# A change to a kernel

A Trainium2 kernel in raw Bass. Each change is traced through the code before it is run; then its result is given, and at the end why.

## The inputs

The reference program's inputs, by name, type and shape:

~~~text
x: float32 [4, 512, 128]
ctx_1024: float32 [4, 32, 128]
mask_BxSxS2_bf1: bool [4, 512, 32]
mask_BxS2_bf1: bool [4, 32]
mask_BxS2_ff1: float32 [4, 32]
L0_xattn_qkv_w: float32 [384, 128]
L0_xattn_qkv_b: float32 [384]
L0_xattn_sa_out_w: float32 [128, 128]
L0_xattn_sa_out_b: float32 [128]
L0_xattn_in_proj_w: float32 [384, 128]
L0_xattn_in_proj_b: float32 [384]
L0_xattn_mha_out_w: float32 [128, 128]
L0_xattn_mha_out_b: float32 [128]
L0_xattn_lin1_w: float32 [512, 128]
L0_xattn_lin1_b: float32 [512]
L0_xattn_lin2_w: float32 [128, 512]
L0_xattn_lin2_b: float32 [128]
L0_xattn_ln1_g: float32 [128]
L0_xattn_ln1_b: float32 [128]
L0_xattn_ln2_g: float32 [128]
L0_xattn_ln2_b: float32 [128]
L0_xattn_ln3_g: float32 [128]
L0_xattn_ln3_b: float32 [128]
L0_ffn_w_switch: float32 [128, 8]
L0_ffn_b_switch: float32 [8]
L0_ffn_w1: float32 [8, 128, 512]
L0_ffn_b1: float32 [8, 512]
L0_ffn_w2: float32 [8, 512, 128]
L0_ffn_b2: float32 [8, 128]
L1_xattn_Wq: float32 [128, 128]
L1_xattn_Wkv: float32 [128, 256]
L1_xattn_Wo: float32 [128, 128]
L1_ffn_slot_query: float32 [1, 16, 128]
L1_ffn_d_Wq: float32 [128, 128]
L1_ffn_d_Wk: float32 [128, 128]
L1_ffn_d_Wv: float32 [128, 128]
L1_ffn_d_Wo: float32 [128, 128]
L1_ffn_d_bq: float32 [128]
L1_ffn_d_bk: float32 [128]
L1_ffn_d_bv: float32 [128]
L1_ffn_d_bo: float32 [128]
L1_ffn_c_Wq: float32 [128, 128]
L1_ffn_c_Wk: float32 [128, 128]
L1_ffn_c_Wv: float32 [128, 128]
L1_ffn_c_Wo: float32 [128, 128]
L1_ffn_c_bq: float32 [128]
L1_ffn_c_bk: float32 [128]
L1_ffn_c_bv: float32 [128]
L1_ffn_c_bo: float32 [128]
L1_ffn_e_ln_g: float32 [16, 128]
L1_ffn_e_ln_b: float32 [16, 128]
L1_ffn_e_W1: float32 [16, 128, 512]
L1_ffn_e_b1: float32 [16, 512]
L1_ffn_e_Wg: float32 [16, 128, 512]
L1_ffn_e_bg: float32 [16, 512]
L1_ffn_e_W2: float32 [16, 512, 128]
L1_ffn_e_b2: float32 [16, 128]
L2_xattn_Wq: float32 [64, 128]
L2_xattn_Wk: float32 [64, 128]
L2_xattn_Wv: float32 [64, 128]
L2_xattn_Wout: float32 [128, 64]
L2_ffn_w_g: float32 [128, 8]
L2_ffn_c_fc: float32 [8, 128, 512]
L2_ffn_c_proj: float32 [8, 512, 128]
L3_xattn_wq: float32 [128, 128]
L3_xattn_bq: float32 [128]
L3_xattn_wk: float32 [128, 128]
L3_xattn_bk: float32 [128]
L3_xattn_wv: float32 [128, 128]
L3_xattn_bv: float32 [128]
L3_xattn_wo: float32 [128, 128]
L3_xattn_bo: float32 [128]
L3_ffn_router_w: float32 [8, 128]
L3_ffn_w1: float32 [8, 128, 256]
L3_ffn_b1: float32 [8, 256]
L3_ffn_w2: float32 [8, 256, 128]
L3_ffn_b2: float32 [8, 128]
~~~

## The kernel

This version passes the check below. Parts that the changes do not touch are left out, as marked.

~~~python
from contextlib import ExitStack
import numpy as np
import concourse.bass as bass
from concourse import mybir
ALU = mybir.AluOpType
ACT = mybir.ActivationFunctionType
AX = mybir.AxisListType
F32 = mybir.dt.float32
BF16 = mybir.dt.bfloat16
F32R = mybir.dt.float32r
U8 = mybir.dt.uint8
U32 = mybir.dt.uint32
P = 128
B = 4
S = 512
D = 128
NK = 32
C = S // P
E = 8
SE = 16
SLOTS = 16
EPS = 1e-5
CAP0 = int(0.5 * B * S / E)
# ... lines 24 to 29 stand in the diff
    "L1": dict(H=2, nk=NK, dh=64, scale=64 ** -0.5),
    "CB": dict(H=16, nk=SLOTS, dh=8, scale=8 ** -0.5),
    "L2": dict(H=1, nk=NK, dh=64, scale=64 ** -0.5),
    "L3": dict(H=16, nk=NK, dh=8, scale=8 ** -0.5),
}
for _a in ATT.values():
# ... lines 36 to 43 left out
BY_DIM = ("L0", "CB", "L3")
def attention(n):
    a = ATT[n]
    return ([("score", n, u) for u in range(a["nu"])] + [("maxima", n)]
            + [("prob", n, g) for g in range(0, a["G"], a["at_once"])] + [("mix", n)])
def folded(n):
    return [("fscore", n), ("fsoft", n), ("turn", "soft", ATT[n]["H"], None, None), ("fout", n)]
# ... lines 51 to 57 stand in the diff
        ("stats", "out", "r"), ("scale", "x3"), ("gain",), ("stats", "x3", "x"), ("scale", "xs"),
        ("turn", "xs", D, None, None), ("router", "wr0"),
        ("choose", "m0"), ("count", "m0"), ("place", "m0")]
SEQ1 = [("stats", "m0", "x"), ("scale", "xn"), ("turn", "xn", D, None, None), *folded("L1"),
        ("stats", "out2", "x"), ("scale", "xn"), ("turn", "xn", D, None, "CB"), ("project", "Dk"), ("values",),
        ("dscore", 0), ("dscore", 1), ("dturn", 0), ("dturn", 1), ("daverage",)]
SEQ2 = [("project", "CBq"), *attention("CB"), ("out", "CBo"),
        ("stats", "out", "x"), ("scale", "xn"), ("turn", "xn", D, None, None), *folded("L2"),
        ("stats", "out2", "x"), ("scale", "xs"), ("turn", "xs", D, None, None), ("router", "wr2"),
        ("choose", "m2"), ("count", "m2"), ("place", "m2")]
SEQ3 = [("stats", "m2", "x"), ("scale", "xn"), ("turn", "xn", D, None, "L3"), ("project", "L3q"), *attention("L3"),
        ("out", "L3o"), ("stats", "out", "x"), ("scale", "xn"), ("turn", "xn", D, None, None), ("router", "wr3")]
# ... lines 70 to 72 left out
WHOLE_TURN = sum(q[0] == "turn" for q in SEQ0 + SEQ1 + SEQ2) - 1
LAST_TURN = sum(q[0] == "turn" for q in SEQ0 + SEQ1 + SEQ2 + SEQ3) - 1
TURNS_TO_SLOTS = sum(q[0] == "turn" for q in SEQ0 + SEQ1)
def wavefront(make, seq):
    stages = [make[name](*how) if name in make else None for name, *how in seq]
# ... lines 78 to 81 left out
SQUARES = [("L0v", 128), ("L0so", 128), ("L0q", 128), ("L0k", 128), ("L0mv", 128), ("L0o", 128),
# ... lines 83 to 85 left out
           ("L3q", 128), ("L3k", 128), ("L3v", 128), ("L3o", 128),
           ("Dq", 128), ("Dk", 128), ("Dv", 128), ("Do", 128),
# ... lines 88 to 124 left out
def constants():
# ... lines 126 to 131 left out
    out[:, slice(*CON_AT["base0"])] = CAP0 * np.arange(E) - 1 - SKIP
    out[:, slice(*CON_AT["base2"])] = CAP2 * np.arange(E) - 1 - SKIP
# ... lines 134 to 152 left out
def build(nc, ins, out):
    ctx = ExitStack()
    with ctx:
        def sb(name, shape, dt=F32):
            return ctx.enter_context(nc.sbuf_tensor(name, shape, dt))
        def under(name, shape):
            with nc.sbuf_tensor(name, shape, F32R) as t:
                return t
# ... lines 161 to 169 stand in the diff
        xT = sb("xT", [P, B, S])
        qTR = under("qTR", [P, B, S])
        qT = sb("qT", [P, B, S])
# ... lines 173 to 197 left out
        NL0, NL2 = B * ATT["L0"]["R"], B * NK
# ... lines 199 to 202 left out
        for n in ("L0", "CB"):
# ... lines 204 to 213 left out
        w1_high = {"m2": ring_r[:, :, :].rearrange("p a b -> p (a b)")[:, 0:E * 512].rearrange("p (e n) -> p e n", e=E),
                   "m3": moe_r[:, E // 2:E // 2 + E // 4, :].rearrange("p a (c n) -> p (a c) n", c=4)}
        w1_low = {"m2": moe_r[:, :, 0:512],
# ... lines 217 to 223 left out
        mv = sb("mv", [P, B * C, 2])
        rstd = sb("rstd", [P, B * C])
        half = sb("half", [P, C])
# ... lines 227 to 255 left out
        zero = sb("zero", [P, D + 1])
        drop = sb("drop", [P, B * C])
        gateT = r_[:, 0:P]
# ... lines 259 to 272 left out
        hTm = xn[:, 0:8, :].rearrange("p a b -> p (a b)")[:, 0:QK * QT]
# ... lines 274 to 276 left out
        xgT = flat[:, 1290:2570].rearrange("p (g n) -> p g n", g=2)
        xg_high = bigR[:, :, :, :].rearrange("p a b n -> p (a b n)")[:, 1290:2570].rearrange("p (g n) -> p g n", g=2)
        xg_low = xTR[:, :, :].rearrange("p a b -> p (a b)")[:, 0:1280].rearrange("p (g n) -> p g n", g=2)
# ... lines 280 to 287 stand in the diff
        ld_vo = sem("ld_vo")
        ld_w = sem("ld_w")
        ld_w2 = sem("ld_w2")
# ... lines 291 to 298 left out
        zeroed, cleared = sem("zeroed"), sem("cleared")
        idx_ready, sent = sem("idx_ready"), sem("sent")
        g_ld = [sem("g_ld0"), sem("g_ld1")]
# ... lines 302 to 309 left out
        dve_chain, pool_chain = sem("dve_chain"), sem("pool_chain")
        negs, masks, minus_half, res_ready = sem("negs"), sem("masks"), sem("minus_half"), sem("res_ready")
        var_ready, rstd_ready = tile_sems("var_ready"), tile_sems("rstd_ready")
# ... lines 313 to 346 left out
        def bc(ap, shape, axes):
            for i in axes:
                ap = ap.unsqueeze(i)
            return ap.to_broadcast(shape)
        units0 = {"m0": 0, "whole": 4 * E, "m2": 4 * E + C * B}
        done0 = {"m0": 0, "whole": E, "m2": E + B}
        cols = lambda c: slice(P * c, P * c + P)
        KV = {"L0": 0, "CB": 1, "L3": 2}
# ... lines 355 to 366 left out
        PLACED = {"m0": dict(cap=CAP0, eg=4, ranks=1, whole=0), "m2": dict(cap=CAP2, eg=1, ranks=2, whole=1)}
        for a in PLACED.values():
            a["nb"] = a["cap"] // P
            a["n"] = E - a["whole"]
            a["steps"] = a["cap"] // P
            a["groups"] = a["n"] // a["eg"]
            a["gb"] = a["nb"] * a["eg"]
            a["pieces"] = 1 if a["cap"] <= 512 else 2
            a["N"] = a["cap"] // a["pieces"]
# ... lines 376 to 385 left out
        whole_y = xn
        def stores(name, experts):
            before = 0 if name == "m0" else 16 * PLACED["m0"]["nb"] * E // 2
            return before + 16 * PLACED[name]["nb"] * experts
        @block.sync
        def _(sp):
# ... lines 392 to 394 left out
            sp.dma_start(sq[:, SQ_AT["L0q"][0]:SQ_AT["L0o"][1]], ins["sq"][:, SQ_AT["L0q"][0]:SQ_AT["L0o"][1]]).then_inc(ld_w, 16)
            sp.dma_start(row[:, ROW_1:], ins["row"][:, ROW_1:].to_broadcast([P, ROW_N - ROW_1])).then_inc(ld_r, 16)
            sp.dma_start(neg_in, ins["neg"]).then_inc(ld_r, 16)
            sp.dma_start(sq[:, SQ_AT["L0o"][1]:], ins["sq"][:, SQ_AT["L0o"][1]:]).then_inc(ld_w2, 16)
            sp.dma_start(wout2[:, :], ins["wout2"]).then_inc(ld_w2, 16)
            moe_load(sp, "m0", moe_w, 512, ld_m0)
# ... lines 401 to 407 stand in the diff
            sp.dma_start(mask2[:, :, :], ins["mask2"].to_broadcast([P, B * NK]).rearrange("p (b k) -> p b k", b=B)).then_inc(ld_s, 16)
            sp.dma_start(mask3[:, :, :], ins["mask3"].to_broadcast([P, B * NK]).rearrange("p (b k) -> p b k", b=B)).then_inc(ld_s, 16)
            sp.dma_start(mask3c[:, :], ins["mask3c"]).then_inc(ld_s, 16)
# ... lines 411 to 424 left out
            def placed_traffic(name, k):
                a = PLACED[name]
                g0 = 0 if name == "m0" else PLACED["m0"]["groups"]
                sp.wait_ge(sent, 16 * B * C * (1 if name == "m0" else 3))
                for g in range(a["groups"]):
                    if g >= 2:
# ... lines 431 to 437 stand in the diff
                    for q in range(a["ranks"]):
                        rows = slice(q * B * S + t * S, q * B * S + (t + 1) * S)
                        sp.dma_start(yg[:, q, C * t:C * t + C, :], res_d[name][rows, :].rearrange("(c p) d -> p c d", p=P)).then_inc(back[t], 16)
            for q in range(RING):
                slot_load(q)
            placed_traffic("m0", 0)
# ... lines 444 to 452 left out
            moe_load(sp, "m2", moe_w, 512, ld_m2)
            placed_traffic("m2", 1)
# ... lines 455 to 460 left out
        def _(pe):
            mm = nc.tensor.matmul
            n = dict(turn=0, proj=0, smax=0, att=0, blk=0, g=0, h=0, normed=0, after_average=0, mix=0)
            source = {"xn": xn, "xs": xs}
            wq = {"L0q": W("L0q"), "Dk": W("Dk"), "CBq": W("CBq"), "L3q": W("L3q")}
            wout = {"L0so": W("L0v"), "L0o": W("L0o"), "CBo": W("CBo"), "L3o": W("L3o")}
            wr = {k: W(k) for k in ("wr0", "wr2", "wr3")}
            def turn(src, width, affine, fold):
                k = n["turn"]
                n["turn"] += 1
# ... lines 471 to 486 left out
            def project(name):
                k = n["turn"] - 1
                n["proj"] += 1
                w = wq[name]
                width = w.shape[1]
                def stage(t):
                    pe.wait_ge(xT_ready, 4 * k + t + 1)
                    mm(ps[2 * t + 1][0:width, :], w, xT[:, t, :], start=True, stop=True).then_inc(proj_mm, 1)
                return stage
            def out_tokens(name):
                w = wout[name]
                width = w.shape[0]
                k = n["turn"] - 1
                mixed_k = n["mix"] - 1
# ... lines 501 to 511 left out
            def up(f):
                k, blk = n["turn"] - 1, n["blk"]
                n["blk"] += 1
                def stage(t):
                    if f == 0:
                        pe.wait_ge(xT_ready, 4 * k + t + 1)
                        pe.wait_ge(ld_w2, 32)
                    if f >= 2:
                        pe.wait_ge(blk_sb[t], blk - 1)
                    mm(ps[2 * t + 1 - f % 2][:, :], W("L0l1")[:, cols(f)], xT[:, t, :], start=True, stop=True).then_inc(blk_mm[t], 1)
# ... lines 522 to 524 left out
                def stage(t):
                    pe.wait_ge(blk_sb[t], blk)
                    for c in range(C):
                        for f in range(4):
                            last = mm(ps[2 * t + 1][:, cols(c)], big[:, f, t, cols(c)], W("L0l2")[:, cols(f)], start=f == 0, stop=f == 3)
                    last.then_inc(out_mm, 1)
                return stage
            def score(name, u):
# ... lines 533 to 536 left out
                def stage(t):
# ... lines 538 to 545 left out
                    for i in range(cpu):
                        o = ps[2 * t + u % 2][:, i * R:(i + 1) * R]
                        if name == "L3":
                            mm(o, row0_r[:, :].to_broadcast([P, P]), bc(m3r[:, t, :], [P, H, NK], [1]), start=True, stop=False)
# ... lines 550 to 552 left out
            def maxima(name):
                H, smax = ATT[name]["H"], n["smax"]
                def stage(t):
                    pe.wait_ge(s_max[t], smax)
                    for c in range(C):
                        last = nc.tensor.transpose(ps[2 * t][0:H, cols(c)], mx[:, C * t + c, 0:H], ident)
                    last.then_inc(m_turned, 1)
                n["att"] += 1
                return stage
            def prob(name, g0):
# ... lines 563 to 566 left out
                rows = PD // a["G"]
# ... lines 568 to 581 left out
            def mix(name):
# ... lines 583 to 603 left out
                def stage(t):
                    pe.wait_ge(xT_ready, 4 * k + t + 1)
                    pe.wait_ge(f_sb, 2)
                    for q in range(C):
                        c = 2 * (q % 2) + q // 2 if name == "L1" else q
                        last = mm(ps[2 * t + 1][:, R * q:R * (q + 1)], xT[:, t, cols(c)], KF[name][:, t, :], start=True, stop=True)
                    last.then_inc(s_mm[t], 1)
# ... lines 611 to 625 left out
            def router(name):
                k = n["turn"] - 1
                def stage(t):
                    pe.wait_ge(xT_ready, 4 * k + t + 1)
                    for c in range(C):
                        last = mm(ps[2 * t + 1][:, c * E:(c + 1) * E], xT[:, t, cols(c)], wr[name], start=True, stop=True)
                    last.then_inc(lg_mm, 1)
                return stage
            def values():
                k = n["turn"] - 1
                def stage(t):
                    pe.wait_ge(xT_ready, 4 * k + t + 1)
                    for c in range(C):
                        last = mm(ps[2 * t][:, cols(c)], xT[:, t, cols(c)], W("Dv"), start=True, stop=True)
                    last.then_inc(dv_mm, 1)
                return stage
            def dscore(g):
                proj = n["proj"] - 1
                def stage(t):
                    if g == 0:
                        pe.wait_ge(proj_ready, 4 * proj + t + 1)
                    else:
                        pe.wait_ge(dv_sb, t + 1)
                    mm(ps[2 * t + 1 - g][:, :], qblk[:, 8 * g:8 * g + 8, :].rearrange("p h s -> p (h s)"), qT[:, t, :],
                       start=True, stop=True).then_inc(blk_mm[t], 1)
                n["blk"] += 1
                return stage
            def dturn(g):
                def stage(t):
                    pe.wait_ge(dnorm[t], g + 1)
                    for c in range(C):
                        last = nc.tensor.transpose(ps[2 * t + 1 - g][:, cols(c)], big[:, g, t, cols(c)], ident)
                    last.then_inc(dp_mm[t], 1)
                return stage
            def daverage():
                def stage(t):
                    pe.wait_ge(dp_sb[t], 2)
                    o = ps[2 * t][:, 0:2 * P]
                    for c in range(C):
                        last = mm(o, r[:, C * t + c, :], probs_T(t, c), start=c == 0, stop=c == C - 1)
                    last.then_inc(da_mm, 1)
                return stage
            def scale(where):
# ... lines 669 to 681 left out
            def fuse():
                def stage(t):
                    if t == 0:
                        pe.wait_ge(ld_vo, 16)
                        pe.wait_ge(ld_c, 32)
                        mm(ps[7][:, 0:D], W("L0v"), W("L0so"), start=True, stop=True)
                        mm(ps[7][:, D:2 * D], V("L0bv").to_broadcast([P, P]), W("L0so"), start=True, stop=True).then_inc(fuse_mm, 1)
                return stage
            def keys():
                def stage(t):
                    if t == 0:
                        pe.wait_ge(ld_w, 16)
                        pe.wait_ge(fused, 2)
                        prepare("L0", keys_in)
                return stage
            make = dict(turn=turn, project=project, fuse=fuse, keys=keys, out=out_tokens, up=up, down=down, score=score, maxima=maxima, prob=prob,
                        mix=mix, fscore=fscore, fsoft=fsoft, fout=fout, router=router, values=values, dscore=dscore, dturn=dturn,
                        daverage=daverage, count=count, scale=scale)
            def prepare(name, keys):
# ... lines 701 to 704 left out
                mm(ps[kb_][0:a["PD"], 0:B * a["nk"]], W(name + "k"), keys, start=True, stop=True).then_inc(k_mm, 1)
# ... lines 706 to 772 left out
            def placed(name, k, loaded, bias, prepares):
# ... lines 774 to 778 left out
                pe.wait_ge(idx_ready, B if name == "m0" else 2 * B + 1)
# ... lines 780 to 787 left out
                pe.wait_ge(sent, 16 * (B * C if name == "m0" else 3 * B * C))
# ... lines 789 to 793 left out
                def turn_group(g):
                    done = sum(1 for q in range(g + 1) if q % 2 == g % 2) + sum(1 for q in range(g0) if q % 2 == g % 2)
                    pe.wait_ge(g_ld[g % 2], 16 * done)
# ... lines 797 to 918 left out
            wavefront(make, SEQ0)
            placed("m0", 0, ld_m0, b2m0, [])
            pe.wait_ge(back[0], 16)
            keep_busy(ps[2], BUSY)
            wavefront(make, SEQ1)
            slot_experts()
            wavefront(make, SEQ2)
            placed("m2", 1, ld_m2, None, ["L3"])
            pe.wait_ge(back[0], 16 * 3)
            keep_busy(ps[2], BUSY)
            wavefront(make, SEQ3)
            mixture(w3, 256, ld_m3, b2_blocks)
        @block.scalar
        def _(act):
            A = nc.scalar.activation
            n = dict(turn=0, proj=0, blk=0, h=0, moe=0, norm=0, scale=0, smax=0, soft=0)
            def turn(src, width, affine, fold):
                k = n["turn"]
                n["turn"] += 1
                def stage(t):
                    act.wait_ge(turned, 4 * k + t + 1)
                    if affine:
                        A(xT[:, t, :], ps[2 * t][:, :], ACT.Identity, bias=V("b" + affine), scale=V("g" + affine)).then_inc(xT_ready, 1)
# ... lines 942 to 948 left out
            def project(name):
                k = n["proj"]
                n["proj"] += 1
                bias = {"L0q": "L0bq", "Dk": "Dbk", "CBq": "CBbq", "L3q": "L3bq"}.get(name)
                def stage(t):
                    act.wait_ge(proj_mm, 4 * k + t + 1)
                    A(qT[:, t, :], ps[2 * t + 1][:, :], ACT.Identity, bias=V(bias) if bias else 0.0).then_inc(proj_ready, 1)
                    if name in ("L0q", "CBq", "L3q"):
                        A(qR[:, t, :], ps[2 * t + 1][:, :], ACT.Identity,
                          bias=V(bias) if bias else 0.0).then_inc(qR_ready, 1)
                return stage
            def prob(name, g0):
# ... lines 961 to 964 left out
                def stage(t):
                    if name == "L3":
                        act.wait_ge(masks, 1)
                    bias = m3c[:, t:t + 1] if name == "L3" else 0.0
                    for g in range(g0, g0 + m):
                        act.wait_ge(blk_mm[t], blk + g - g0 + 1)
                        A(big[0:RB, g, t, :], ps[2 * t + 1 - g % 2][0:RB, :], ACT.Exp, bias=bias, scale=a["scale"]).then_inc(blk_sb[t], 1)
                return stage
            def fsoft(name):
                smax, f = n["smax"], n["soft"]
                n["soft"] += 1
                def stage(t):
                    act.wait_ge(s_max[t], smax)
                    A(soft(name, t), soft(name, t), ACT.Exp, scale=ATT[name]["scale"]).then_inc(f_exp, 1)
# ... lines 979 to 981 left out
            def up(f):
                blk = n["blk"]
                n["blk"] += 1
                def stage(t):
                    act.wait_ge(blk_mm[t], blk + 1)
                    A(big[:, f, t, :], ps[2 * t + 1 - f % 2][:, :], ACT.Relu, bias=V("L0bl1", f)).then_inc(blk_sb[t], 1)
                return stage
            def dscore(g):
                blk = n["blk"]
                n["blk"] += 1
                def stage(t):
                    act.wait_ge(dmax[t], g + 1)
                    A(big[:, g, t, :], ps[2 * t + 1 - g][:, :], ACT.Exp, bias=dm[:, t, g:g + 1],
                      scale=ATT["CB"]["scale"], accum_out=dsum[:, t, g:g + 1]).then_inc(blk_sb[t], 1)
                return stage
            def dturn(g):
                def stage(t):
                    act.wait_ge(dp_mm[t], g + 1)
                    A(big[:, 2 + g, t, :], ps[2 * t + 1 - g][:, :], ACT.Identity).then_inc(dp_sb[t], 1)
                return stage
            def stats(added, dst):
                n["norm"] += 1
                return None
            def scale(where):
                k, norm = n["scale"], n["norm"]
                n["scale"] += 1
                src = r if norm in (2, 3, NORM_X3) else x
                dst = {"xn": xn, "xs": xs, "x3": xn}[where]
                def stage(t):
                    act.wait_ge(nm_ready, 4 * k + t + 1)
                    if norm == NORM_X3 + 1 and t < B - 1:
                        act.wait_ge(var_ready[t + 1], norm)
                    for c in range(C * t + C - ACT_SHARE, C * t + C):
                        last = A(dst[:, c, 0:D], src[:, c, :], ACT.Identity, bias=negmean[:, c:c + 1], scale=rstd[:, c:c + 1])
                    last.then_inc(tok_act, 1)
                return stage
            def round_keys(name):
# ... lines 1019 to 1031 stand in the diff
                n["moe"] += 1
            def whole_high():
                for t in range(B):
# ... lines 1035 to 1044 left out
            def placed(name, k, fn, bias):
                a = PLACED[name]
                for i in range(a["n"]):
                    e = i + a["whole"]
                    if i >= 2 or name == "m2":
                        act.wait_ge(gy_mm, done0[name] + (a["steps"] * (i - 1) if i else -1))
                    if name == "m2" and i == 1:
# ... lines 1052 to 1077 left out
            A(early[:, :], half[:, 0:1], ACT.Identity)
            act.wait_ge(ld_c, 32)
            wavefront(make, SEQ0)
            placed("m0", 0, ACT.Relu, "m0b1")
            wavefront(make, SEQ1)
# ... lines 1083 to 1087 left out
            wavefront(make, SEQ2)
# ... lines 1089 to 1091 left out
            placed("m2", 1, ACT.Gelu, None)
            wavefront(make, SEQ3)
# ... lines 1094 to 1096 left out
        def _(dve):
            v = nc.vector
            n = dict(chain=0, out=0, smax=0, att=0, lg=0, norm=0, fold=0, two=0, mix=0, soft=0)
            nb = B * C
            def link(i):
                n["chain"] += 1
                i.then_inc(dve_chain, 1)
                dve.wait_ge(dve_chain, n["chain"])
            def chunks(t):
                return slice(C * t, C * t + C)
            def stats(added, dst):
# ... lines 1108 to 1112 left out
                def stage(t):
                    tt = chunks(t)
                    if fold:
                        dve.wait_ge(res_ready, 4 * (fold - 1) + t + 1)
                    if added == "out":
# ... lines 1118 to 1121 left out
                        before = d[:, tt, :] if out_k else bc(ROW("so_b"), [P, C, D], [1])
                        link(v.tensor_tensor(d[:, tt, :], before, bank[:, :].rearrange("p (c d) -> p c d", c=C), ALU.add))
# ... lines 1124 to 1129 left out
                    elif added == "x3":
                        dve.wait_ge(x3_gain, t + 1)
                        dve.wait_ge(b3_in, t + 1)
                        link(v.tensor_tensor(x[:, tt, :], x[:, tt, :], xn[:, tt, :], ALU.add))
# ... lines 1134 to 1140 left out
                    for c in range(C):
                        i = v.bn_aggr(mv[:, C * t + c, :], st[:, C * t + c, :])
                    i.then_inc(var_ready[t], 1)
                return stage
            def scale(where):
# ... lines 1146 to 1148 left out
                def stage(t):
                    dve.wait_ge(rstd_ready[t], k)
# ... lines 1151 to 1160 left out
            def turn(src, width, affine, fold):
# ... lines 1162 to 1169 left out
                def stage(t):
                    dve.wait_ge(s_mm[t], smax)
                    c0 = C * t + u * cpu
                    src = ps[2 * t + u % 2][:, 0:cpu * R].rearrange("p (c h k) -> p c h k", c=cpu, h=H)
                    v.tensor_reduce(mx[:, c0:c0 + cpu, 0:H], src, AX.X, ALU.max).then_inc(s_max[t], 1)
                return stage
            def maxima(name):
                H, att = ATT[name]["H"], n["att"]
                n["att"] += 1
                def stage(t):
                    dve.wait_ge(m_turned, 4 * att + t + 1)
                    v.tensor_copy(mT[0:H, t, :], ps[2 * t][0:H, :]).then_inc(mT_ready, 1)
                return stage
            def fscore(name):
                n["smax"] += 1
                smax, H = n["smax"], ATT[name]["H"]
                def stage(t):
                    dve.wait_ge(s_mm[t], smax)
                    s_ = ps[2 * t + 1][:, 0:C * ATT[name]["R"]].rearrange("p (c h k) -> p c h k", c=C, h=H)
                    mask = bc(madd_t[:, t, :, :], [P, C, H, NK], [2]) if name == "L1" else bc(madd2[:, t, :], [P, C, H, NK], [1, 1])
                    top = mx[:, chunks(t), 0:H]
                    link(v.tensor_tensor(soft(name, t), s_, mask, ALU.add))
                    link(v.tensor_reduce(top, soft(name, t), AX.X, ALU.max))
                    v.tensor_tensor(soft(name, t), soft(name, t), bc(top, [P, C, H, NK], [3]), ALU.subtract).then_inc(s_max[t], 1)
                return stage
            def fsoft(name):
                f, H = n["soft"], ATT[name]["H"]
                n["soft"] += 1
                def stage(t):
                    dve.wait_ge(f_exp, 4 * f + t + 1)
                    total = rs[:, chunks(t), 0:H]
                    link(v.tensor_reduce(total, soft(name, t), AX.X, ALU.add))
                    link(v.reciprocal(total, total))
                    v.tensor_tensor(soft(name, t), soft(name, t), bc(total, [P, C, H, NK], [3]), ALU.mult).then_inc(tok_ready, 1)
                return stage
            def mix(name):
                att, k = n["att"] - 1, n["mix"]
                n["mix"] += 1
                def stage(t):
                    dve.wait_ge(z_mm, 4 * k + t + 1)
                    if 4 * k + t:
                        dve.wait_ge(mixed, 4 * k + t)
                    link(v.reciprocal(rz[:, :], ps[2 * t + 1][:, :]))
                    dve.wait_ge(av_mm, 4 * att + t + 1)
                    v.tensor_tensor(xT[:, t, :], ps[2 * t][:, :], rz[:, :], ALU.mult).then_inc(mixed, 1)
                return stage
            def router(name):
                k = n["lg"]
                n["lg"] += 1
                def stage(t):
                    dve.wait_ge(lg_mm, 4 * k + t + 1)
                    s_ = ps[2 * t + 1][:, 0:C * E].rearrange("p (c e) -> p c e", e=E)
                    if name == "wr0":
                        link(v.tensor_tensor(lg[:, chunks(t), :], s_, bc(ROW("sw_b"), [P, C, E], [1]), ALU.add))
                    else:
                        link(v.tensor_copy(lg[:, chunks(t), :], s_))
                return stage
            def values():
                def stage(t):
                    dve.wait_ge(dv_mm, t + 1)
                    v.tensor_copy(r[:, chunks(t), :], ps[2 * t][:, :].rearrange("p (c d) -> p c d", c=C)).then_inc(dv_sb, 1)
                return stage
            def dscore(g):
                blk = dblk0 + g
                def stage(t):
                    dve.wait_ge(blk_mm[t], blk + 1)
                    link(v.tensor_reduce(dm[:, t, g:g + 1], ps[2 * t + 1 - g][:, :], AX.X, ALU.max))
                    v.tensor_scalar(dm[:, t, g:g + 1], dm[:, t, g:g + 1], -ATT["CB"]["scale"], None, ALU.mult).then_inc(dmax[t], 1)
                return stage
            dblk0 = sum(banks_used(q) for q in SEQ0 + SEQ1)
            def dturn(g):
                def stage(t):
                    dve.wait_ge(blk_sb[t], dblk0 + g + 1)
                    link(v.reciprocal(drs[:, t, g:g + 1], dsum[:, t, g:g + 1]))
                    v.tensor_scalar(big[:, g, t, :], big[:, g, t, :], drs[:, t, g:g + 1], None, ALU.mult).then_inc(dnorm[t], 1)
                return stage
            def daverage():
                def stage(t):
# ... lines 1248 to 1250 left out
                    link(v.tensor_tensor(pair[:, :, :], ps[2 * t][:, 0:2 * P].rearrange("p (h s) -> p h s", h=SE),
                                         bc(K("CB_dim"), [P, SE, SLOTS], [2]), ALU.mult))
# ... lines 1253 to 1256 left out
            def first_largest(src, dst, kk):
                m = kk.stop - kk.start
                link(v.tensor_reduce(gm[:, kk], src, AX.X, ALU.max))
                link(v.tensor_tensor(gt[:, kk, :], src, bc(gm[:, kk], [P, m, E], [2]), ALU.is_equal))
                link(v.tensor_tensor(gt[:, kk, :], gt[:, kk, :], bc(K("first"), [P, m, E], [1]), ALU.mult))
                link(v.tensor_reduce(gs[:, kk], gt[:, kk, :], AX.X, ALU.max))
                v.tensor_tensor(dst, gt[:, kk, :], bc(gs[:, kk], [P, m, E], [2]), ALU.is_equal).then_inc(oh_ready, 1)
            def places(counted, kk, capacity, base):
# ... lines 1265 to 1268 left out
                link(v.tensor_tensor(g, counted, bc(K(base), [P, m, E], [1]), ALU.add))
# ... lines 1270 to 1273 left out
                def stage(t):
                    first_largest(lg[:, chunks(t), :], oh[:, chunks(t), :], chunks(t))
                return stage
            def place(name):
                k = 0 if name == "m0" else 1
                def stage(t):
                    dve.wait_ge(cum_mm, 4 * k + t + 1)
                    places(ps[2 * t][:, 0:C * E].rearrange("p (c e) -> p c e", e=E), chunks(t), PLACED[name]["cap"],
                           "base0" if name == "m0" else "base2")
                return stage
            def prepared(name):
# ... lines 1285 to 1289 left out
                kb_, vb_ = (6, 7) if name == "L0" else (0, 1)
                o, i_ = kts[0:a["PD"], 0:B * a["nk"]], ps[kb_][0:a["PD"], 0:B * a["nk"]]
                b = {"L0": "L0bk", "L3": "L3bk", "CB": "CBbk"}.get(name)
# ... lines 1293 to 1297 left out
                RB, PD = a["RB"], a["PD"]
                o = vr[0:RB, :, 0:PD]
                i_ = ps[vb_][0:RB, 0:B * PD].rearrange("p (b d) -> p b d", b=B)
                b = {"L0": "L0mvb", "L3": "L3vb", "CB": "CBvb"}.get(name)
                if b:
                    v.tensor_tensor(o, i_, bc(ROW(b)[0:RB, :], [RB, B, PD], [1]), ALU.add).then_inc(v_sb, 1)
                else:
                    v.tensor_copy(o, i_).then_inc(v_sb, 1)
            def fuse():
                def stage(t):
                    if t == 0:
                        dve.wait_ge(fuse_mm, 1)
                        v.tensor_tensor(W("L0v"), ps[7][:, 0:D], ident, ALU.add).then_inc(fused, 1)
                        dve.wait_ge(ld_r0, 16)
                        v.tensor_tensor(ROW("so_b"), ROW("so_b"), ps[7][:, D:2 * D], ALU.add).then_inc(fused, 1)
                return stage
            def keys():
                def stage(t):
# ... lines 1316 to 1321 stand in the diff
                        v.tensor_copy(neg[0:16, :], neg_in).then_inc(negs, 1)
                        v.tensor_copy(tri[:, :], K("tri"))
# ... lines 1324 to 1330 stand in the diff
                part = lambda i, m: ps[0][0:m, cols(i)].rearrange("p (b k) -> p b k", b=B)
                v.tensor_copy(kf_t[:, cols(0)], ps[0][:, cols(0)])
                v.tensor_copy(kf_t[0:64, cols(1)], ps[0][0:64, cols(2)])
                for c in range(2):
                    v.tensor_tensor(vf_t["L1"][:, :, c, :, :], bc(part(1, P), [P, B, 2, NK], [2]),
                                    bc(K("L1_dim"), [P, B, 2, NK], [1, 3]), ALU.mult)
                v.tensor_copy(vf_t["L2"], bc(part(3, 64), [64, B, C, NK], [2])).then_inc(f_sb, 1)
# ... lines 1338 to 1346 left out
            def second_largest():
                v.scalar_tensor_tensor(out=lg2[:, :, :], in0=oh[:, 0:nb, :], scalar=-BIG, in1=lg[:, :, :],
                                       op0=ALU.mult, op1=ALU.add)
                v.tensor_tensor(ga[:, :, :], lg[:, :, :], bc(gm[:, :], [P, nb, E], [2]), ALU.subtract).then_inc(gate_e, 1)
# ... lines 1351 to 1359 left out
            def evacuate(name, k):
                a = PLACED[name]
                nb_, gb_, eg = a["nb"], a["gb"], a["eg"]
                g0 = 0 if name == "m0" else PLACED["m0"]["groups"]
                def group(g):
# ... lines 1365 to 1367 left out
                    for j in range(0, gb_, 4):
                        m = min(4, gb_ - j)
                        piece = slice(j * P, (j + m) * P)
                        if name == "m2":
# ... lines 1372 to 1386 left out
                for i_ in range(a["n"]):
# ... lines 1388 to 1390 left out
                    if name == "m2":
# ... lines 1392 to 1401 left out
            def fetched(name, t):
                ranks = PLACED[name]["ranks"]
                dve.wait_ge(back[t], 16 * (1 if name == "m0" else 3))
# ... lines 1405 to 1424 left out
            wavefront(make, SEQ0)
# ... lines 1426 to 1428 left out
            for c in range(nb):
                i = v.scalar_tensor_tensor(out=x[:, c, :], in0=xs[:, c, 0:D], scalar=drop[:, c:c + 1], in1=x[:, c, :],
# ... lines 1431 to 1434 left out
            v.tensor_tensor(qblk[:, :, :], bc(dqT[:, :], [P, SE, SLOTS], [1]), bc(K("CB_dim"), [P, SE, SLOTS], [2]),
# ... lines 1436 to 1443 left out
            v.tensor_scalar(m3r[:, :, :], mask3[:, :, :], -1.0, 1e4 / ATT["L3"]["scale"], ALU.add, ALU.mult).then_inc(masks, 1)
            fold_weights()
            evacuate("m0", 0)
            dve.wait_ge(sent, 16 * nb)
            wavefront(make, SEQ1)
# ... lines 1449 to 1452 left out
            v.bn_aggr(mv[:, 0, :], st[:, 0, :]).then_inc(o_var, 1)
            dve.wait_ge(o_rstd, 1)
            link(v.tensor_scalar(hrow, orow[:, :], mv[:, 0, 0:1], rstd[:, 0:1], ALU.subtract, ALU.mult))
# ... lines 1456 to 1478 left out
            wavefront(make, SEQ2)
# ... lines 1480 to 1487 left out
            places(ps[2][:, E:(nb + 1) * E].rearrange("p (c e) -> p c e", e=E), slice(nb, 2 * nb), CAP2, "base2")
# ... lines 1489 to 1493 left out
            link(v.tensor_tensor(lg2[:, :, :], lg2[:, :, :], bc(gs[:, :], [P, nb, E], [2]), ALU.mult))
# ... lines 1495 to 1505 left out
            evacuate("m2", 1)
            v.tensor_tensor(b2_blocks, bc(b2m3[:, :], [P, C, D], [1]), bc(K("chunk"), [P, C, D], [2]), ALU.mult)
            wavefront(make, SEQ3)
# ... lines 1509 to 1518 left out
            link(v.tensor_tensor(ga[:, :, :], ga[:, :, :], bc(gs[:, :], [P, nb, E], [2]), ALU.mult))
# ... lines 1520 to 1523 left out
            v.tensor_tensor(gate[:, :, :], lg2[:, :, :], bc(gs[:, :], [P, nb, E], [2]), ALU.mult).then_inc(gate_ready, 1)
            dve.wait_ge(gate_ready, 1)
            add_bias_rows()
            experts()
        @block.gpsimd
        def _(pool):
# ... lines 1530 to 1535 stand in the diff
                pool.wait_ge(pool_chain, n["chain"])
            def rstd_of(rows, t, width, done):
                tt = slice(C * t, C * t + width)
                link(g_.tensor_scalar(rstd[0:rows, tt], mv[0:rows, tt, 1], EPS, None, ALU.add))
                g_.tensor_tensor(rstd[0:rows, tt], rstd[0:rows, tt], half[0:rows, 0:width], ALU.pow).then_inc(done, 1)
            def stats(added, dst):
                n["norm"] += 1
                k = n["norm"]
# ... lines 1544 to 1551 stand in the diff
            def turn(src, width, affine, fold):
                k = n["turn"]
                n["turn"] += 1
                normed = n["scale"] - 1
                if not fold:
                    return None
                def stage(t):
                    pool.wait_ge(tok_ready, 4 * k + t + 1)
                    pool.wait_ge(tok_act, 4 * normed + t + 1)
                    tt = slice(C * t, C * t + C)
                    over = lambda ap: bc(ap, [P, C, D], [1])
                    if fold in ("mo", "l2"):
                        if t == 0:
                            pool.wait_ge(ld_r, 32)
                            link(g_.tensor_tensor(ROW("b" + affine), ROW("b" + affine), ROW(fold + "_b"), ALU.add))
                        link(g_.tensor_tensor(r[:, tt, :], xn[:, tt, :], over(ROW("g" + affine)), ALU.mult))
                        i = g_.tensor_tensor(r[:, tt, :], r[:, tt, :], over(ROW("b" + affine)), ALU.add)
# ... lines 1569 to 1575 stand in the diff
                k = n["scale"] - 1
                def stage(t):
                    pool.wait_ge(x3_dve, t + 1)
                    pool.wait_ge(tok_act, 4 * k + t + 1)
                    tt = slice(C * t, C * t + C)
# ... lines 1581 to 1586 stand in the diff
                    tt = slice(C * t, C * t + C)
                    g_.tensor_tensor(x[:, tt, :], x[:, tt, :], bc(ROW("b3"), [P, C, D], [1]), ALU.add).then_inc(b3_in, 1)
                return stage
            def maxima(name):
                if name not in ("CB", "L3"):
                    return None
                mix, w, width, loaded = ("m2", moe_w, 512, ld_m2) if name == "CB" else ("m3", w3, 256, ld_m3)
                def stage(t):
                    if t == 0:
                        pool.wait_ge(loaded, 32 * E)
                    for e in (2 * t, 2 * t + 1):
                        link(g_.tensor_copy(w1_high[mix][:, e, :], w[:, e, 0:width]))
                        g_.tensor_tensor(w1_low[mix][:, e, :], w[:, e, 0:width], w1_high[mix][:, e, :].bitcast(F32),
                                         ALU.subtract).then_inc(split, 1)
                return stage
            def router(name):
                if name != "wr3":
                    return None
                def stage(t):
                    pool.wait_ge(x_high, B + t + 1)
                    g_.tensor_tensor(xnR[:, t, :], xT[:, t, :], qTR[:, t, :].bitcast(F32), ALU.subtract).then_inc(x_low, 1)
# ... lines 1608 to 1614 stand in the diff
                def stage(t):
                    if t == 0:
                        pool.wait_ge(cleared, 64)
                    pool.wait_ge(idx_ready, 4 * k + t + 1)
                    for c in range(C * t, C * t + C):
                        send(name, c)
                return stage
            def repeat(name, keys):
# ... lines 1623 to 1626 left out
                g_.tensor_copy(rep[:, :, 0:a["RB"]].rearrange("p b (h k) -> p b h k", h=a["hb"]),
                               bc(keys, [P, B, a["hb"], a["nk"]], [2])).then_inc(kv_rep, 1)
            def keys_by_heads(name):
# ... lines 1630 to 1633 left out
                for b in range(B):
                    i = g_.tensor_tensor(KB[name][0:PD, b, :].rearrange("p (h k) -> p h k", h=H),
                                     bc(kts[0:PD, b * nk:(b + 1) * nk], [PD, H, nk], [1]),
                                     bc(K(name + "_dim")[0:PD, :], [PD, H, nk], [2]), ALU.mult)
                i.then_inc(kb_ready, 1)
            def values_by_heads(name):
# ... lines 1640 to 1644 left out
                over = lambda ap: ap.rearrange("p b (g h d) -> p (b g) h d", h=a["hb"], d=dh)
                i = g_.tensor_tensor(over(VB[name]), over(vr[:, :, :]), bc(sel, [P, B * G, a["hb"], dh], [1, 3]), ALU.mult)
                i.then_inc(kv_ready, 1)
# ... lines 1648 to 1664 stand in the diff
                    for b in range(a["nb"]):
                        pool.wait_ge(gy_sb, done0[name] + i * a["nb"] + b + 1)
                        at = (40 if seen else 0) + (i + a["whole"]) * a["nb"] + b
                        g_.indirect_dma_start(out=res_d[name], out_offset=bass.IndirectOffsetOnAxis(ap=dest[:, at:at + 1], axis=0),
                                              in_=ysb[:, i % 2, cols(b)], in_offset=None, bounds_check=a["ranks"] * B * S - 1,
                                              oob_is_err=False).then_inc(gy_st[i % 2], 16)
            g_.memset(zero[:, 0:D], 0.0)
            g_.memset(zero[:, D:D + 1], SKIP).then_inc(zeroed, 1)
            g_.memset(attT[:, :], 0.0).then_inc(zeroed, 1)
            g_.memset(half[:, :], -0.5).then_inc(minus_half, 1)
            pool.wait_ge(minus_half, 1)
            pool.wait_ge(ld_c, 32)
            repeat("L0", heads_in)
            wavefront(make, SEQ0)
            deliver("m0", 0)
            wavefront(make, SEQ1)
            pool.wait_ge(turned, 4 * TURNS_TO_SLOTS)
            g_.memset(hTm[:, :], 0.0).then_inc(slot_zero, 1)
            pool.wait_ge(o_var, 1)
            rstd_of(P, 0, 1, o_rstd)
            pool.wait_ge(slot_rows, 1)
            g_.memset(uTm[:, :, :], 0.0).then_inc(slot_zero, 1)
            pool.wait_ge(slot_rows, 6)
            repeat("CB", oT[:, :, :])
            by_heads("CB")
            repeat("L3", heads_in)
            wavefront(make, SEQ2)
            pool.wait_ge(idx_ready, 2 * B + 1)
            for j in range(B * C, 2 * B * C):
                send("m2", j)
            pool.wait_ge(sent, 16 * 3 * B * C)
            by_heads("L3")
            deliver("m2", 1)
            wavefront(make, SEQ3)
def kernel(**inputs):
# ... lines 1700 to 1706 left out
    squares = {
        "L0v": qkv[256:384], "L0so": T(i["L0_xattn_sa_out_w"]), "L0q": T(inp[0:128]), "L0k": T(inp[128:256]),
# ... lines 1709 to 1712 left out
        "L3q": T(i["L3_xattn_wq"]), "L3k": T(i["L3_xattn_wk"]), "L3v": T(i["L3_xattn_wv"]), "L3o": T(i["L3_xattn_wo"]),
        "Dq": i["L1_ffn_d_Wq"], "Dk": i["L1_ffn_d_Wk"], "Dv": i["L1_ffn_d_Wv"], "Do": i["L1_ffn_d_Wo"],
# ... lines 1715 to 1729 left out
    rows = {
# ... lines 1731 to 1738 left out
    given = {
# ... lines 1740 to 1742 left out
        "row": np.concatenate([rows[k] for k, _ in ROWS])[None, :],
# ... lines 1744 to 1755 left out
    for name, a in given.items():
        a = np.ascontiguousarray(a)
        arrays[f"in_{name}"] = a
        ins[name] = nc.dram_tensor(f"in_{name}", a.shape, mybir.dt.from_np(a.dtype), kind="ExternalInput").ap()
    out = nc.dram_tensor("out_x", (B, S, D), F32, kind="ExternalOutput").ap()
# ... lines 1761 to 1763 left out
~~~

## The check

Each version is built for the chip and then run in the instruction-level simulator with its race detector on. The run must end, and the outputs must be finite and agree with the reference within bounds. A version can fail by a data race, a semaphore race, a deadlock, NaN or inf, wrong values, a read of memory that it has not written, or a refusal by the build. The simulator fills memory that was never written with NaN and refuses most reads of bytes that still belong to an earlier tile.

## Change 1, to the kernel above

~~~diff
--- before.py
+++ after.py
@@ -24,6 +24,7 @@
 CAP2 = int(2 * 1.25 * B * S / E)
 CAP2 += CAP2 % 2
 SKIP = 1e6
+PITCH = 144
 BIG = 1e30
 ATT = {
     "L0": dict(H=8, nk=NK, dh=16, scale=16 ** -0.5),
@@ -51,7 +52,7 @@
 def banks_used(q):
     return ATT[q[1]]["at_once"] if q[0] == "prob" else 1 if q[0] == "up" else 0
 SEQ0 = [("stats", None, "x"), ("scale", "xn"), ("fuse",), ("turn", "xn", D, None, None), ("keys",), ("out", "L0so"),
-        ("stats", "out", "r"), ("scale", "xn"), ("turn", "xn", D, "1", "mo"), ("heads",), ("project", "L0q"), ("round",),
+        ("stats", "out", "r"), ("scale", "xn"), ("turn", "xn", D, "1", "mo"), ("heads",), ("project", "L0q"),
         *attention("L0"),
         ("out", "L0o"),
         ("stats", "out", "r"), ("scale", "xn"), ("turn", "xn", D, "2", "l2"), *[("up", f) for f in range(4)], ("down",),
@@ -161,9 +162,9 @@
         def sem(name):
             return ctx.enter_context(nc.semaphore(name))
         x = sb("x", [P, B * C, D])
-        r_ = sb("r", [P, B * C * (D + 1)])
+        r_ = sb("r", [P, B * C * (D + 1) + PITCH - D - 1])
         r = r_[:, 0:B * C * D].rearrange("p (a d) -> p a d", d=D)
-        xs = r_[:, :].rearrange("p (a d) -> p a d", d=D + 1)
+        xs = r_[:, 0:B * C * (D + 1)].rearrange("p (a d) -> p a d", d=D + 1)
         xnR = under("xnR", [P, B, S])
         xn = sb("xn", [P, B * C, D])
         xTR = under("xTR", [P, B, S])
@@ -280,8 +281,8 @@
         hid = flat[:, 2570:7690].rearrange("p (g f n) -> p g f n", g=2, f=4)
         yg = flat[:, 0:4096].rearrange("p (k c d) -> p k c d", k=2, c=B * C)
         ysb = qT[:, :, :].rearrange("p a b -> p (a b)")[:, 0:1280].rearrange("p (g n) -> p g n", g=2)
-        tok_d = {"m0": nc.dram_tensor("tok0", (E * CAP0, D + 1), F32, kind="Internal").ap(),
-                 "m2": nc.dram_tensor("tok2", (E * CAP2, D + 1), F32, kind="Internal").ap()}
+        tok_d = {"m0": nc.dram_tensor("tok0", (E * CAP0, PITCH), F32, kind="Internal").ap(),
+                 "m2": nc.dram_tensor("tok2", (E * CAP2, PITCH), F32, kind="Internal").ap()}
         res_d = {"m0": nc.dram_tensor("res0", (B * S, D), F32, kind="Internal").ap(),
                  "m2": nc.dram_tensor("res2", (2 * B * S, D), F32, kind="Internal").ap()}
         ps = [ctx.enter_context(nc.psum_tensor(f"ps{i}", [P, 512], F32)) for i in range(8)]
@@ -401,7 +402,7 @@
             sp.wait_ge(zeroed, 1)
             for name, a in PLACED.items():
                 nb = E * a["nb"]
-                sp.dma_start(tok_d[name].rearrange("(p b) d -> p b d", b=nb), bc(zero[:, :], [P, nb, D + 1], [1])).then_inc(cleared, 16)
+                sp.dma_start(tok_d[name][:, 0:D + 1].rearrange("(p b) d -> p b d", b=nb), bc(zero[:, :], [P, nb, D + 1], [1])).then_inc(cleared, 16)
                 nb = a["ranks"] * B * C
                 sp.dma_start(res_d[name].rearrange("(p b) d -> p b d", b=nb), bc(zero[:, 0:D], [P, nb, D], [1])).then_inc(cleared, 16)
             sp.dma_start(mask_tok[:, :, :], ins["mask"].rearrange("b (c p) k -> p (b c) k", p=P)).then_inc(ld_s, 16)
@@ -431,7 +432,7 @@
                         sp.wait_ge(gT_s, g0 + g - 1)
                     rows = slice((a["whole"] + g) * a["gb"] * P, (a["whole"] + g + 1) * a["gb"] * P)
                     sp.dma_start(xg[:, g % 2, 0:a["gb"] * (D + 1)].rearrange("p (b d) -> p b d", d=D + 1),
-                                 tok_d[name][rows, :].rearrange("(b p) d -> p b d", p=P)).then_inc(g_ld[g % 2], 16)
+                                 tok_d[name][rows, 0:D + 1].rearrange("(b p) d -> p b d", p=P)).then_inc(g_ld[g % 2], 16)
                 for i in range(2):
                     sp.wait_ge(gy_st[i], stores(name, (a["n"] + 1 - i) // 2))
                 for t in range(B):
@@ -1019,13 +1020,13 @@
                 a = ATT[name]
                 act.wait_ge(kb_ready, KV[name] + 1)
                 A(KR[name][0:a["PD"], :, :], KB[name][0:a["PD"], :, :], ACT.Identity).then_inc(kr_ready, 1)
-            def round_():
-                def stage(t):
-                    if t == 0:
+            def heads():
+                def stage(t):
+                    if t == B - 1:
                         round_keys("L0")
                 return stage
             make = dict(stats=stats, scale=scale, turn=turn, project=project, prob=prob, up=up, dscore=dscore, dturn=dturn, score=counted, fscore=counted, fsoft=fsoft)
-            make["round"] = round_
+            make["heads"] = heads
             def chances():
                 act.wait_ge(gate_e, n["moe"] + 1)
                 A(ga[:, :, :], ga[:, :, :], ACT.Exp).then_inc(gate_ep, 1)
@@ -1316,6 +1317,9 @@
                     if t == 0:
                         dve.wait_ge(ld_r, 32)
                         prepared("L0")
+                return stage
+            def heads():
+                def stage(t):
                     if t == B - 1:
                         v.memset(neg[:, :].bitcast(F32), 0.0).then_inc(negs, 1)
                         dve.wait_ge(negs, 1)
@@ -1324,7 +1328,7 @@
                         v.tensor_copy(ones[:, :], K("ones"))
                 return stage
             make = dict(choose=choose, place=place, stats=stats, scale=scale, turn=turn, score=score, maxima=maxima, fscore=fscore, fsoft=fsoft, router=router,
-                        values=values, dscore=dscore, dturn=dturn, daverage=daverage, mix=mix, fuse=fuse, keys=keys)
+                        values=values, dscore=dscore, dturn=dturn, daverage=daverage, mix=mix, fuse=fuse, keys=keys, heads=heads)
             def fold_weights():
                 dve.wait_ge(f_mm, 1)
                 dve.wait_ge(kv_ready, 1)
@@ -1530,6 +1534,7 @@
             g_ = nc.gpsimd
             heads_in = keys_in.rearrange("p (b k) -> p b k", b=B)
             n = dict(norm=0, chain=0, turn=0, scale=0)
+            residual = []
             def link(i):
                 n["chain"] += 1
                 i.then_inc(pool_chain, 1)
@@ -1544,8 +1549,11 @@
                 def stage(t):
                     pool.wait_ge(var_ready[t], k)
                     tt = slice(C * t, C * t + C)
+                    n["chain"] += 1
+                    g_.tensor_scalar(rstd[:, tt], mv[:, tt, 1], EPS, None, ALU.add).then_inc(pool_chain, 1)
                     g_.tensor_scalar(negmean[:, tt], mv[:, tt, 0], -1.0, None, ALU.mult)
-                    rstd_of(P, t, C, rstd_ready[t])
+                    pool.wait_ge(pool_chain, n["chain"])
+                    g_.tensor_tensor(rstd[:, tt], rstd[:, tt], half[:, :], ALU.pow).then_inc(rstd_ready[t], 1)
                     pool.wait_ge(rstd_ready[t], k)
                     g_.tensor_tensor(negmean[:, tt], negmean[:, tt], rstd[:, tt], ALU.mult).then_inc(nm_ready, 1)
                 return stage
@@ -1569,7 +1577,8 @@
                     else:
                         i = g_.tensor_tensor(x[:, tt, :], x[:, tt, :], over(ROW(fold + "ob")), ALU.add)
                     i.then_inc(res_ready, 1)
-                return stage
+                residual.append(stage)
+                return None
             def scale(where):
                 n["scale"] += 1
             def gain():
@@ -1581,6 +1590,8 @@
                     g_.tensor_tensor(xn[:, tt, :], xn[:, tt, :], bc(ROW("g3"), [P, C, D], [1]), ALU.mult).then_inc(x3_gain, 1)
                 return stage
             def up(f):
+                if f == 0:
+                    return residual.pop()
                 if f != 1:
                     return None
                 def stage(t):
@@ -1608,7 +1619,7 @@
                 return stage
             def send(name, j):
                 g_.indirect_dma_start(out=tok_d[name], out_offset=bass.IndirectOffsetOnAxis(ap=to_slot[:, j:j + 1], axis=0),
-                                      in_=xs[:, j % (B * C), :], in_offset=None, bounds_check=E * PLACED[name]["cap"] - 1,
+                                      in_=r_[:, j % (B * C) * (D + 1):j % (B * C) * (D + 1) + PITCH], in_offset=None, bounds_check=E * PLACED[name]["cap"] - 1,
                                       oob_is_err=False).then_inc(sent, 16)
             def place(name):
                 k = 0 if name == "m0" else 1
@@ -1648,17 +1659,16 @@
             def by_heads(name):
                 keys_by_heads(name)
                 values_by_heads(name)
-            def prob(name, g):
+            def heads():
+                return residual.pop()
+            def project(name):
+                return residual.pop() if name in ("Dk", "L3q") else None
+            def keys():
                 def stage(t):
                     if t == 0:
-                        values_by_heads("L0")
-                return stage if name == "L0" and g == 0 else None
-            def heads():
-                def stage(t):
-                    if t == 0:
-                        keys_by_heads("L0")
-                return stage
-            make = dict(prob=prob, heads=heads, gain=gain, place=place, stats=stats, scale=scale, turn=turn, up=up, maxima=maxima, router=router)
+                        by_heads("L0")
+                return stage
+            make = dict(keys=keys, heads=heads, project=project, gain=gain, place=place, stats=stats, scale=scale, turn=turn, up=up, maxima=maxima, router=router)
             def deliver(name, seen):
                 a = PLACED[name]
                 for i in range(a["n"]):
~~~

### Trace

1. Hunks in order.
- `PITCH = 144` is added.
- `("round",)` leaves SEQ0.
- `r_` grows from 16*129 = 2064 to 2079 columns (60 bytes per partition); `xs` stays on columns 0:2064.
- `tok_d` rows go from 129 to 144.
- The clear and the group load of `tok_d` are narrowed to `0:D + 1`.
- ACT: `round_keys("L0")` moves from `round`, t == 0, to `heads`, t == 3.
- DVE: `neg`, `tri` and `ones` move from `keys`, t == 3, to `heads`, t == 3.
- Pool: `stats` issues `negmean` between the two `rstd` steps. `turn` queues its residual in `residual`, popped by `heads`, `up(0)` and `project`.
- Pool: `send` reads 144 columns of `r_`. Both halves of `by_heads("L0")` move to `keys`, t == 0.

2. Does each deferred residual go to the right place? Four turns carry a fold: "mo", "l2", "CB" and "L3". The first is followed by `heads`, the second by `up` with f = 0, the third by `("project", "Dk")` and the fourth by `("project", "L3q")`. `project` for "L0q" and "CBq" returns None. The list holds at most one entry, and `k` and `normed` were captured when the turn was made. The pops match.

3. Can a residual now come too late? "mo" and "l2" read `xn` and write `r`; the next DVE user of the result runs `dve.wait_ge(res_ready, 4 * (fold - 1) + t + 1)`. The next `scale` on ACT waits `nm_ready`, which Pool raises in its own later stage. The order of the folds is unchanged, so the count is too: 1 to 4, 5 to 8, 9 to 12, 13 to 16. For "CB" only `x` is touched, while `values` writes `r`. This closes.

4. Pool `stats`: `rstd` add, then `negmean` from `mv`, then `pool.wait_ge(pool_chain, n["chain"])`, then the power. The Trainium skill's GPSIMD page says consecutive Pool instructions are no barrier between cores. The wait for the add is kept. `negmean` raises nothing before the last multiply reads it. Does that multiply read a stale `negmean`? The same operand had no own semaphore before, and was followed by the chained add and the power. Now the power alone stands between. The multiply reads exactly the partitions each core wrote itself, with `rstd_ready[t]` waited on after the power, which was issued later on the same engine. The page's stale case is partitions of a different core, which is not this one.

5. `by_heads("L0")` at `keys`, t == 0. Pool now waits there for the key and value copies that DVE makes in `prepared("L0")` at its own `keys`, t == 0, from `prepare("L0", keys_in)` on PE at the same stage. `repeat("L0", heads_in)` precedes SEQ0. No producer needs a later Pool stage in the printed lines. The waits inside and where `VB["L0"]` lies are left out.

6. DVE `heads`: `dve.wait_ge(ld_r, 32)` in `keys`, t == 0, still comes first on DVE, so `neg_in` is loaded. `ones` and `tri` carry no increment, but later DVE increments (`mT_ready`, `mixed`) stand behind them. With stages staggered one per tile, `maxima` of tile 0 is at least one diagonal after `heads` of tile 3 when L0 has two score units. The unit count is left out. Whether `neg_in` shares bytes with something `project` writes is left out as well.

7. ACT `heads`, t == 3: who needs `kr_ready`? The rounded keys can only be meant for `score`, whose waits are left out. Number the stages: `heads` s, `project` s+1, `score` u = 0 at s+2. On a diagonal schedule `score` of tile 0 sits on diagonal s+2, and ACT rounds on diagonal s+3. Is there a cycle? If each diagonal runs tile 0 first, PE stops at `score` of tile 0 before issuing `project` of tile 1. ACT would then wait at `act.wait_ge(proj_mm, 4 * k + t + 1)` for tile 1 and never reach `round_keys`: a hang. If each diagonal runs tile 3 first, PE issues `project` of tile 1 before that `score`, and ACT reaches `heads` of tile 3 first on diagonal s+3: no hang. The loop of `wavefront` (lines 78 to 81) is left out, so this stays a real but undecided risk.

8. `tok_d` widths. The clear writes `[nb*128 rows, 129]` through `[:, 0:D + 1]`, with the source `bc(zero, [P, nb, D + 1])`: shapes agree. For m0, CAP0 = 128, so 8*128 rows over 128 partitions gives nb = 8. The load takes columns 0:129 only. So columns 129:144 are never read back, and their contents cannot reach `xg`.

9. `send`, bounds. Slice start j % 16 * 129, width 144. j = 0 gives 0:144, j = 7 gives 903:1047, j = 15 gives 1935:2079. The last ends exactly at the new width, so nothing is out of bounds.

10. `send`, order with the neighbour. j = 3 reads 387:531, which includes 516:531, the first 15 columns of chunk 4 in tile 1. `scale` "xs" stands five stages before `place`, so with a one-stage stagger tile 1's scale is earlier on DVE than tile 0's `place`, whose result Pool awaits by `pool.wait_ge(idx_ready, 4 * k + t + 1)`. ACT takes only the last `ACT_SHARE` chunks of a tile, so chunk 4 is DVE's unless that share is all four. Later writers of `r` sit behind `dve.wait_ge(sent, 16 * nb)` for the sends of m0 and behind `pool.wait_ge(sent, 16 * 3 * B * C)` for those of m2. No race is shown.

11. `send`, who wrote the bytes? j = 15 reads 1935:2079. Columns 1935:2064 are chunk 15 of `xs`. Who writes 2064:2079? `xs` ends at 2064, `r` at 2048, `gateT` covers 0:128. These 15 columns exist only since this change, and no hunk adds a memset or a copy for them. The last chunk of m0, and j = 15 and j = 31 of m2, therefore read 128 x 15 floats that no printed line has written. The simulator holds NaN there. They land in pad columns of `tok_d` that nobody reads, so the outputs cannot be poisoned; but the read itself is one the check names. A left-out write of these 15 columns through `r_` would be the only cover, and none is printed.

12. Space: 60 bytes per partition more, a small growth, so no sum is formed. The `under` and `sb` pairs still follow each other directly.

13. Weighing. The `heads` hang would be met first, but it depends on the unseen order inside a diagonal. The read of `r_[:, 2064:2079]` by the last `send` of each round happens on every schedule and has no printed writer. The rest closes, or rests on left-out lines without a sign of fault. The forecast is a refused read of never-written memory at the first `send` of chunk 15, with a hang second. A pass remains possible if the simulator lets a DMA carry unwritten pad bytes.

Verdict before the run: it reads memory that it has not written, or goes out of bounds (chance of passing: 37 in 100).

### Result

The version read memory that it had not written, or went out of bounds.

~~~text
RuntimeError: Attempt to read data for sbuf tensor r (id: 7) accessed memory that's partially uninitialized
~~~

## Trying a fix

Step 11 found it: the message's tensor `r` is `r_`, "partially uninitialized" because chunk 15's `send` reads columns 1935:2079 and 2064:2079 have no printed writer. One completed write of the tail before SEQ0 serves all three such sends; narrowing the read would undo the 144-column rows.

~~~diff
--- before.py
+++ after.py
@@ -1683,4 +1683,5 @@
             g_.memset(attT[:, :], 0.0).then_inc(zeroed, 1)
             g_.memset(half[:, :], -0.5).then_inc(minus_half, 1)
+            link(g_.memset(r_[:, B * C * (D + 1):], 0.0))
             pool.wait_ge(minus_half, 1)
             pool.wait_ge(ld_c, 32)
~~~

The memset fills exactly the 15 tail columns, outside `r`, `xs` and `gateT`, and `link` waits for it before Pool issues any send. `pool_chain` rises once more, but its waits use `n["chain"]`. No space is added. The refused send stands behind SEQ0's attention, so the hang of step 7 is unlikely. What remains is a race hidden until now, for instance between the sends' reads of a neighbouring chunk and its writers, or in the moved stages. Chance of passing: 85 in 100.

The patched version passed the check.

The pass confirms that the tail of `r_` was the only fault the check reported, and shows no hang or race behind it; the patched version was not run on a chip. The memset quiets the check while every result stays as it was, at the price of one memset and one wait on Pool. "narrowing the read would undo the 144-column rows" is false: `tok_d` is declared `(E * CAP0, PITCH)` whatever `send` reads; only the 144-column sends would go.

## Why change 1 failed

The deciding rule is the check's own, here for a DMA's source in SBUF: no read of memory that the kernel has not written, whether or not the bytes are used later. Before the change `send` took `xs[:, j % (B * C), :]`, 129 columns per chunk, so it had no tail.

By the code a chip would lose nothing: the pad bytes land in columns of `tok_d` outside the only printed load, `tok_d[name][rows, 0:D + 1]`.

The trace in hindsight. The forecast was right. Steps 8, 9 and 11 decide the case, and they hold.

The hang left open in step 7 rested on the unprinted loop of `wavefront` and the unprinted waits of `score`. The patched version has the same ACT `heads` lines and its run ended, so the simulator met no hang there. The gaps of steps 5, 6 and 10 (waits of `by_heads`, what `neg_in` shares, `ACT_SHARE`) raised no error in that run either; on a chip they are not run. Step 13's doubt whether a DMA may carry unwritten pad bytes is settled by the message: the read is refused.

To carry over. When a DMA's source row is widened past its data to match a padded pitch, work out the last row's slice and find who writes the columns added to the allocation, even if the padding is discarded later.
